# A change to a kernel

A Trainium2 kernel in raw Bass. Each change is traced through the code before it is run; then its result is given, and at the end why.

## The inputs

From the reference program:

~~~python
kernel_name = 'mk_adaln_d2_jaxref_r8_8f4403'
~~~

The reference program's inputs, by name, type and shape:

~~~text
L0_attn_x: float32 [2, 1024, 128]
L0_attn_w_qkv: float32 [384, 128]
L0_attn_w_proj: float32 [128, 128]
L0_attn_b_proj: float32 [128]
L0_attn_lambda_q1: float32 [4]
L0_attn_lambda_k1: float32 [4]
L0_attn_lambda_q2: float32 [4]
L0_attn_lambda_k2: float32 [4]
L0_attn_sub_norm_w: float32 [8]
L0_ffn_Wqkv: float32 [6, 128, 3072]
L0_ffn_q_scale: float32 [6, 64]
L0_ffn_k_scale: float32 [6, 64]
L0_ffn_Wo: float32 [6, 1024, 128]
L0_ffn_ln_g: float32 [6, 128]
L0_ffn_ln_b: float32 [6, 128]
L0_ffn_W1: float32 [6, 128, 682]
L0_ffn_b1: float32 [6, 682]
L0_ffn_W2: float32 [6, 341, 128]
L0_ffn_b2: float32 [6, 128]
L0_c: float32 [2, 128]
L0_wmod: float32 [128, 768]
L1_attn_Wq: float32 [128, 1024]
L1_attn_Wk: float32 [128, 1024]
L1_attn_Wv: float32 [128, 1024]
L1_attn_Wo: float32 [1024, 128]
L1_attn_bo: float32 [128]
L1_ffn_router_indices: int32 [256, 2]
L1_ffn_routing_weights: float32 [256, 8]
L1_ffn_gate_up_proj: float32 [8, 128, 256]
L1_ffn_gate_up_proj_bias: float32 [8, 256]
L1_ffn_down_proj: float32 [8, 128, 128]
L1_ffn_down_proj_bias: float32 [8, 128]
L1_c: float32 [2, 128]
L1_wmod: float32 [128, 768]
~~~

## The kernel

This version passes the check below. Parts that the changes do not touch are left out, as marked.

~~~python
from contextlib import ExitStack
import numpy as np
import concourse.bass as bass
from concourse import mybir
ALU = mybir.AluOpType
ACT = mybir.ActivationFunctionType
AX = mybir.AxisListType
F32 = mybir.dt.float32
BF16 = mybir.dt.bfloat16
I32 = mybir.dt.int32
ds = bass.ds
P = 128
D = 128
BATCHES, N = 2, 1024
TILES_PER_BATCH = N // P
TILES = BATCHES * TILES_PER_BATCH
STATE = BATCHES * (N + 1) + 1
DEPTH = 6
HEADS_B, DH, W = 16, 64, 32
INNER = HEADS_B * DH
MLP = int(D * 4 * 2 / 3)
CHUNKS = ((0, 128), (128, 128), (256, MLP - 256))
QK_SCALE = 8.0
NORM_FLOOR = 1e-12
GROUP = 512
GROUPS = BATCHES * N // GROUP
HEADS_A, HD_A = 16, 4
VD_A = 2 * HD_A
MAPS = BATCHES * HEADS_A * 2
SCALE_A = HD_A ** -0.5
LAMBDA_INIT = 0.8 - 0.6
EPS_A = 1e-5
SHRINK = 2.0 ** -10
CLIP_A = 2.0 ** 66
OVERFLOW_A = 2.0 ** 128 * SHRINK ** 2 / VD_A
TERMS = 6
TERMS_Q = ("hi", "hi", "mid", "mid", "hi", "lo")
TERMS_K = ("hi", "mid", "hi", "mid", "lo", "hi")
RING = 4
PAIRS_A = MAPS // 2
HEADS_C = 16
FLOOR_C = 0.001
EXPERTS = 8
INTER = 128
ROUTED = 256
TOP_K = 2
LIMIT = 7.0
ALPHA = 1.702
# ... lines 49 to 63 left out
def band_constants():
    a = (np.arange(P) % W)[:, None]
    k = np.arange(W)[None, :]
    before = np.where(k >= a, 0.0, -1e30)
    own = np.where(k <= a, 0.0, -1e30)
    band = np.repeat(np.concatenate([before, own], 1)[:, None, :], TILES, 1)
    for b in range(BATCHES):
        band[0:W, b * TILES_PER_BATCH, 0:W] = -1e30
    return np.ascontiguousarray(band.astype(np.float32))
def group_column(n):
    return (n // 2) * (N + 1) + 1 + (n % 2) * GROUP
def layer_norm(nc, tag, res, src, dst, scale, shift, groups, width, eps, update=None, staggered=False):
    mean_mat, ident = res["mean_mat"], res["ident"]
    chunks = width // P
    with nc.cleanup_on_exit(), ExitStack() as ctx:
        def sb(name, shape, dt=F32):
            return ctx.enter_context(nc.sbuf_tensor(tag + name, shape, dt))
        def sem(name):
            return nc.alloc_semaphore(tag + name)
# ... lines 83 to 87 left out
        ps_mean = [ctx.enter_context(nc.psum_tensor(tag + f"ps_mean{i}", [P, 512], F32)) for i in range(2)]
        ps_var = [ctx.enter_context(nc.psum_tensor(tag + f"ps_var{i}", [P, 512], F32)) for i in range(2)]
        ps_spread = [ctx.enter_context(nc.psum_tensor(tag + f"ps_spread{i}", [P, 512], F32)) for i in range(2)]
# ... lines 91 to 122 left out
        def _(act):
            for n in range(len(groups)):
                act.wait_ge(centred_ready, n + 1)
                if n >= 2:
                    act.wait_ge(var_ready, n - 1)
                act.activation(square[n % 2][:], centred[n % 2][:], ACT.Square).then_inc(square_ready, 1)
                act.wait_ge(var_ready, n + 1)
                act.activation(sd[n % 2][:], ps_var[n % 2][:, 0:chunks], ACT.Sqrt, bias=eps).then_inc(sd_ready, 1)
# ... lines 131 to 139 left out
            def centre(n):
                at = groups[n][0]
                dve.wait_ge(mean_ready, n + 1)
                if n >= 2:
                    dve.wait_ge(square_ready, n - 1)
                dve.tensor_tensor(centred[n % 2][:], src[:, at:at + width], ps_mean[n % 2][:, 0:width], ALU.subtract).then_inc(centred_ready, 1)
# ... lines 146 to 164 left out
STATE_GROUPS = [(group_column(n), n // 2) for n in range(GROUPS)]
def load_and_modulate(nc, res, x_in, consts_in, c_in, wmod_in):
    x, ident, mod = res["x"], res["ident"], res["mod"]
    with nc.cleanup_on_exit(), ExitStack() as ctx:
        def sb(name, shape, dt=F32):
            return ctx.enter_context(nc.sbuf_tensor("p_" + name, shape, dt))
        def sem(name):
            return nc.alloc_semaphore("p_" + name)
        tokens = sb("tokens", [P, TILES, D])
        band = sb("band", [P, TILES, 2 * W])
        c_cols = sb("c_cols", [P, 2, BATCHES])
        silu = sb("silu", [P, 2, BATCHES])
# ... lines 177 to 181 left out
        ps_x = [ctx.enter_context(nc.psum_tensor(f"p_ps_x{i}", [P, 512], F32)) for i in range(2)]
        ps_mod = ctx.enter_context(nc.psum_tensor("p_ps_mod", [P, 2, 6, BATCHES], F32))
# ... lines 184 to 195 left out
        def _(sp):
            sp.dma_start(ident[:], consts_in["ident"]).then_inc(ident_in, 16)
            sp.dma_start(tokens[:], x_in.rearrange("b (t p) d -> p (b t) d", p=P)).then_inc(x_loaded, 16)
            sp.dma_start(res["rope_base"][:], consts_in["rope"]).then_inc(consts_loaded, 16)
            sp.dma_start(band[:], consts_in["band"]).then_inc(consts_loaded, 16)
            sp.dma_start(res["causal"][:], consts_in["causal"]).then_inc(consts_loaded, 16)
            sp.dma_start(res["head_mean"][:], consts_in["head_mean"]).then_inc(consts_loaded, 16)
            sp.wait_ge(x_loaded, 16)
            sp.wait_ge(consts_loaded, 64)
        @block.gpsimd
        def _(pool):
            for t in (x, res["y"], res["z"]):
                pool.memset(t[:], 0.0).then_inc(set_up, 1)
            pool.memset(res["mean_mat"][:], 1.0 / D).then_inc(set_up, 1)
            pool.memset(res["eps"][:], 1e-5).then_inc(set_up, 1)
            pool.memset(res["inner_tile"][:], 1.0).then_inc(set_up, 1)
            pool.wait_ge(set_up, 6)
            for b in range(BATCHES):
                pool.memset(res["inner_tile"][:, b * TILES_PER_BATCH:b * TILES_PER_BATCH + 1], 0.0).then_inc(set_up, 1)
        @block.scalar
        def _(act):
            for i in range(2):
                for b in range(BATCHES):
                    act.dma_start(c_cols[:, i, b:b + 1], c_in[i][b].rearrange("(p o) -> p o", o=1)).then_inc(mod_loaded, 16)
                act.dma_start(wmod[i][:], wmod_in[i]).then_inc(mod_loaded, 16)
            act.wait_ge(mod_loaded, 96)
            act.activation(silu[:], c_cols[:], ACT.Silu).then_inc(silu_ready, 1)
# ... lines 223 to 238 left out
        def _(dve):
# ... lines 240 to 244 left out
            dve.wait_ge(consts_loaded, 64)
            dve.tensor_copy(res["band"][:], band[:]).then_inc(steps, 1)
            dve.tensor_copy(res["ident_b"][:], ident[:]).then_inc(steps, 1)
            dve.wait_ge(mod_ready, 1)
            dve.tensor_copy(raw[:], ps_mod[:]).then_inc(steps, 1)
# ... lines 250 to 261 left out
def project_maps(nc, res, h, ins):
    ident = res["ident"]
    terms_q, terms_k, v_aug = res["terms_q"], res["terms_k"], res["v_aug"]
    with nc.cleanup_on_exit(), ExitStack() as ctx:
        def sb(name, shape, dt=F32):
            return ctx.enter_context(nc.sbuf_tensor("q_" + name, shape, dt))
        def sem(name):
            return nc.alloc_semaphore("q_" + name)
# ... lines 270 to 278 left out
        ps_w = ctx.enter_context(nc.psum_tensor("q_ps_w", [P, 4, D], F32))
        ps_qk = [ctx.enter_context(nc.psum_tensor(f"q_ps_qk{i}", [P, GROUP], F32)) for i in range(2)]
        ps_v = [ctx.enter_context(nc.psum_tensor(f"q_ps_v{i}", [P, 4, D], F32)) for i in range(2)]
# ... lines 282 to 316 left out
        def _(pool):
            pool.memset(v_aug[:], 1.0).then_inc(ones_set, 1)
        @block.tensor
        def _(pe):
# ... lines 321 to 325 left out
            for i in range(2):
                for n in range(GROUPS):
                    G = i * GROUPS + n
# ... lines 329 to 378 left out
def join_maps(nc, res):
    x, joined, head_mean, ident = res["x"], res["joined"], res["head_mean"], res["ident"]
    with nc.cleanup_on_exit(), ExitStack() as ctx:
        def sb(name, shape, dt=F32):
            return ctx.enter_context(nc.sbuf_tensor("j_" + name, shape, dt))
        def sem(name):
            return nc.alloc_semaphore("j_" + name)
        CH = GROUP // P
# ... lines 387 to 398 left out
        ps_den = ctx.enter_context(nc.psum_tensor("j_ps_den", [P, 2, CH, HEADS_A], F32))
        ps_inv = ctx.enter_context(nc.psum_tensor("j_ps_inv", [P, 2, GROUP], F32))
        ps_ms = ctx.enter_context(nc.psum_tensor("j_ps_ms", [P, CH, HEADS_A], F32))
        ps_kept = ctx.enter_context(nc.psum_tensor("j_ps_kept", [P, GROUP], F32))
        ps_y = ctx.enter_context(nc.psum_tensor("j_ps_y", [P, GROUP], F32))
# ... lines 404 to 423 left out
        def _(pool):
            pool.memset(eps[:], EPS_A * SHRINK * SHRINK).then_inc(eps_set, 1)
        @block.vector
        def _(dve):
            def invert(n):
                dve.wait_ge(den_turned, n + 1)
                if n >= 2:
                    dve.wait_ge(inv_widened, n - 1)
                dve.reciprocal(inv[n % 2][:], ps_den[:]).then_inc(inv_ready, 1)
# ... lines 433 to 445 left out
            def keep(n):
                dve.wait_ge(rms_ready, n + 1)
                dve.reciprocal(inv_rms[n % 2][:], rms[n % 2][:]).then_inc(inv_rms_ready, 1)
                dve.wait_ge(inv_rms_ready, n + 1)
                if n >= 2:
                    dve.wait_ge(kept_spread, n - 1)
                dve.scalar_tensor_tensor(out=kept[n % 2][:], in0=ps_ms[:].unsqueeze(3).to_broadcast([P, CH, HEADS_A, VD_A]), scalar=OVERFLOW_A,
                                         in1=inv_rms[n % 2][:].unsqueeze(3).to_broadcast([P, CH, HEADS_A, VD_A]),
                                         op0=ALU.is_lt, op1=ALU.mult).then_inc(kept_ready, 1)
            def update(n):
                at = group_column(n)
                dve.wait_ge(gated_ready, n + 1)
                dve.tensor_tensor(x[:, at:at + GROUP], x[:, at:at + GROUP], gated[n % 2][:], ALU.add).then_inc(x_ready, 1)
            invert(0)
            for n in range(GROUPS):
                join(n)
                if n + 1 < GROUPS:
                    invert(n + 1)
                keep(n)
                dve.wait_ge(kept_spread, n + 1)
                if n >= 2:
                    dve.wait_ge(y_ready, n - 1)
                dve.tensor_tensor(normed[n % 2][:], diff[n % 2][:], ps_kept[:], ALU.mult).then_inc(normed_ready, 1)
                if n >= 1:
                    update(n - 1)
            update(GROUPS - 1)
        @block.scalar
        def _(act):
            def widen(n):
                act.wait_ge(inv_ready, n + 1)
                if n >= 2:
                    act.wait_ge(inv_spread, n - 1)
                act.activation(inv_wide[n % 2][:].rearrange("p s c h e -> p (s c h) e"),
                               inv[n % 2][:].rearrange("p s c h -> p (s c h)").unsqueeze(2).to_broadcast([P, 2 * CH * HEADS_A, VD_A]), ACT.Copy).then_inc(inv_widened, 1)
            act.wait_ge(eps_set, 1)
            widen(0)
            for n in range(GROUPS):
                b = n // 2
                act.wait_ge(clipped_ready, n + 1)
                if n >= 2:
                    act.wait_ge(ms_ready, n - 1)
                act.activation(square[n % 2][:], clipped[n % 2][:], ACT.Square, scale=SHRINK).then_inc(square_ready, 1)
                if n + 1 < GROUPS:
                    widen(n + 1)
                act.wait_ge(ms_ready, n + 1)
                if n >= 2:
                    act.wait_ge(inv_rms_ready, n - 1)
                act.activation(rms[n % 2][:], ps_ms[:], ACT.Sqrt, bias=eps[:, 0:1]).then_inc(rms_ready, 1)
                act.wait_ge(y_ready, n + 1)
                if n >= 2:
                    act.wait_ge(x_ready, n - 1)
                act.activation(gated[n % 2][:], ps_y[:], ACT.Identity, scale=res["mod"][:, 0, 2, b:b + 1], bias=res["gated_bias"][:, b:b + 1]).then_inc(gated_ready, 1)
        @block.tensor
        def _(pe):
            head_column = head_mean[:, ::VD_A]
            def denominators_of(n):
                b, lo = n // 2, (n % 2) * GROUP
                if n >= 1:
                    pe.wait_ge(inv_ready, n)
                for side in range(2):
                    for c in range(CH):
                        last_mm = pe.matmul(ps_den[:, side, c, :], joined[b][:, 1, side, lo + P * c:lo + P * c + P], head_column, start=True, stop=True)
                last_mm.then_inc(den_turned, 1)
                pe.wait_ge(inv_widened, n + 1)
                if n >= 1:
                    pe.wait_ge(mean_ready, n)
                for side in range(2):
                    for c in range(CH):
                        last_mm = pe.matmul(ps_inv[:, side, P * c:P * c + P], inv_wide[n % 2][:, side, c].rearrange("p h e -> p (h e)"),
                                            ident[:], start=True, stop=True)
                last_mm.then_inc(inv_spread, 1)
            denominators_of(0)
            for n in range(GROUPS):
                if n + 1 < GROUPS:
                    denominators_of(n + 1)
                pe.wait_ge(square_ready, n + 1)
                if n >= 1:
                    pe.wait_ge(kept_ready, n)
                for c in range(CH):
                    last_mm = pe.matmul(ps_ms[:, c, :], square[n % 2][:, P * c:P * c + P], head_column, start=True, stop=True)
                last_mm.then_inc(ms_ready, 1)
                pe.wait_ge(kept_ready, n + 1)
                if n >= 1:
                    pe.wait_ge(normed_ready, n)
                for c in range(CH):
                    last_mm = pe.matmul(ps_kept[:, P * c:P * c + P], kept[n % 2][:, c].rearrange("p h e -> p (h e)"),
                                        ident[:], start=True, stop=True)
                last_mm.then_inc(kept_spread, 1)
                pe.wait_ge(normed_ready, n + 1)
                if n >= 1:
                    pe.wait_ge(gated_ready, n)
                pe.matmul(ps_y[:], res["w_proj"][:], normed[n % 2][:], start=True, stop=True).then_inc(y_ready, 1)
def attention_maps(nc, res):
    terms_q, terms_k, v_aug, joined, ident = res["terms_q"], res["terms_k"], res["v_aug"], res["joined"], res["ident"]
    ident_b = res["ident_b"]
    with nc.cleanup_on_exit(), ExitStack() as ctx:
        def sb(name, shape, dt=F32):
            return ctx.enter_context(nc.sbuf_tensor("a_" + name, shape, dt))
        def pb(name, shape, dt=F32):
            return ctx.enter_context(nc.psum_tensor("a_" + name, shape, dt))
        def sem(name):
            return nc.alloc_semaphore("a_" + name)
        T8 = TILES_PER_BATCH
        ROWS = HD_A * TERMS
        UNITS = 2 * T8
        LEAD = 9
        HALVES = 4 * T8
        PARTS = 2 * T8
        SLOTS = 18
        EXPS = exp_of(HALVES * PAIRS_A - 1) + 1
        WARM = 24
        WARM_SLOTS = (8,)
        q_op = [sb(f"q_op{i}", [P, N], BF16) for i in range(RING)]
        k_op = [sb(f"k_op{i}", [P, N], BF16) for i in range(RING)]
        expT = sb("expT", [P, SLOTS * 512])
        minus_max = [sb(f"minus_max{i}", [P, 2, 2, T8]) for i in range(2)]
        max_hi = [sb(f"max_hi{i}", [P, 2, T8], BF16) for i in range(2)]
        max_rows = [sb(f"max_rows{i}", [4 * T8, P], BF16) for i in range(2)]
        outT = [sb(f"outT{i}", [P, 512]) for i in range(2)]
        ps_max = [pb(f"ps_max{i}", [P, N]) for i in range(2)]
        ps_scoresT = pb("ps_scoresT", [P, 3 * 512])
        ps_out = pb("ps_out", [P, 512])
        ps_row = ps_scoresT[0:4 * T8, 1024:1024 + P]
        ones_set = sem("ones_set")
        operands_in = [sem(f"operands_in{i}") for i in range(RING)]
        max_scores = sem("max_scores")
        max_taken = sem("max_taken")
        max_hi_ready = sem("max_hi_ready")
        max_lo_ready = sem("max_lo_ready")
        row_turned = sem("row_turned")
        row_held = sem("row_held")
        row_in = [sem(f"row_in{i}") for i in range(RING)]
        scoresT_ready = sem("scoresT_ready")
        exp_ready = sem("exp_ready")
        part_weighed = sem("part_weighed")
        out_held = sem("out_held")
        out_sent = [sem(f"out_sent{i}") for i in range(2)]
        def group(side, copy):
            return 32 * (2 * side + copy)
        def slot_of_unit(u):
            i = u - UNITS - LEAD
            return 4 * (i // 3) + 1 + i % 3
        turn_at = {}
        for p in range(1, PAIRS_A):
            turn_at[(slot_of_unit(UNITS * p + UNITS - 1) + 4) // 2 * 2 + 1] = p
        part_at, w = {}, 0
        for e in range(5, EXPS):
            if w < 3 * (e // 4) + e % 4 - 3 and not (e - 1 in part_at and w % PARTS == 0):
                part_at[e] = w
                w += 1
        left_over = range(w, PARTS * PAIRS_A)
        block = ctx.enter_context(nc.Block())
        @block.sync
        def _(sp):
            def operands(p):
                slot = p % RING
                for side in range(2):
                    for copy in range(2):
                        lo = group(side, copy)
                        sp.dma_start(q_op[slot][lo:lo + ROWS, :], terms_q[2 * p + side]).then_inc(operands_in[slot], 16)
                        sp.dma_start(k_op[slot][lo:lo + ROWS, :], terms_k[2 * p + side]).then_inc(operands_in[slot], 16)
            def rows(p):
                slot = p % RING
                sp.wait_ge(row_held, p + 1)
                for side in range(2):
                    for copy in range(2):
                        lo = group(side, copy) + ROWS
                        sp.dma_start(q_op[slot][lo:lo + 2, :], max_rows[p % 2][2 * T8 * side:2 * T8 * side + 2 * T8, :]).then_inc(row_in[slot], 16)
            def store(p):
                b, head = divmod(p, HEADS_A)
                at = VD_A * head
                sp.wait_ge(out_held, p + 1)
                for side in range(2):
                    for half in range(2):
                        for kind in range(2):
                            lo = group(side, half) + VD_A * kind
                            sp.dma_start(joined[b][at:at + VD_A, kind, side, 512 * half:512 * half + 512],
                                         outT[p % 2][lo:lo + VD_A, :]).then_inc(out_sent[p % 2], 16)
            for p in range(RING - 1):
                sp.wait_ge(ones_set, p + 1)
                operands(p)
            rows(0)
            for p in range(PAIRS_A):
                if p == 0:
                    sp.wait_ge(ones_set, RING)
                else:
                    sp.wait_ge(part_weighed, PARTS * p)
                if p + RING - 1 < PAIRS_A:
                    operands(p + RING - 1)
                if p + 1 < PAIRS_A:
                    rows(p + 1)
                if p >= 1:
                    store(p - 1)
            store(PAIRS_A - 1)
            for done in out_sent:
                sp.wait_ge(done, 128 * PAIRS_A // 2)
        @block.gpsimd
        def _(pool):
            for t in k_op:
                pool.memset(t[:], 1.0).then_inc(ones_set, 1)
            for p in range(PAIRS_A):
                pool.wait_ge(max_taken, UNITS * (p + 1))
                if p >= 2:
                    pool.wait_ge(max_lo_ready, p - 1)
                pool.tensor_copy(max_hi[p % 2][:], minus_max[p % 2][:, :, 0, :]).then_inc(max_hi_ready, 1)
                pool.wait_ge(max_hi_ready, p + 1)
                pool.tensor_tensor(minus_max[p % 2][:, :, 1, :], minus_max[p % 2][:, :, 0, :], max_hi[p % 2][:], ALU.subtract).then_inc(max_lo_ready, 1)
        @block.scalar
        def _(act):
            def row_copy(p):
                act.wait_ge(row_turned, p + 1)
                if p >= 2:
                    act.wait_ge(row_in[(p - 2) % RING], 64 * ((p - 2) // RING + 1))
                act.activation(max_rows[p % 2][:], ps_row, ACT.Copy).then_inc(row_held, 1)
            def out_copy(p):
                act.wait_ge(part_weighed, PARTS * (p + 1))
                if p >= 2:
                    act.wait_ge(out_sent[p % 2], 128 * (p // 2))
                act.activation(outT[p % 2][:], ps_out[:], ACT.Copy).then_inc(out_held, 1)
            row_copy(0)
            for e in range(EXPS):
                first = 3 * (e // 2) + 2 * (e % 2)
                size = min(2 - e % 2, HALVES * PAIRS_A - first)
                end = first + size
                if e in turn_at:
                    row_copy(turn_at[e])
                act.wait_ge(scoresT_ready, end)
                if end > SLOTS:
                    act.wait_ge(part_weighed, 2 * ((end - 1 - SLOTS) // 4 + 1))
                to, at = 512 * (first % SLOTS), 512 * (first % 3)
                act.activation(expT[:, to:to + 512 * size], ps_scoresT[:, at:at + 512 * size], ACT.Exp, scale=SCALE_A).then_inc(exp_ready, 1)
                if e in part_at and part_at[e] % PARTS == PARTS - 1:
                    out_copy(part_at[e] // PARTS)
            out_copy(PAIRS_A - 1)
        @block.tensor
        def _(pe):
            def max_scores_of(u):
                p, qt, side = u // UNITS, u % UNITS // 2, u % 2
                slot = p % RING
                if u % UNITS == 0:
                    pe.wait_ge(operands_in[slot], 128 * (p // RING + 1))
                if u >= 2:
                    pe.wait_ge(max_taken, u - 1)
                for half in range(2):
                    lo = group(side, half)
                    last_mm = pe.matmul(ps_max[u % 2][:, 512 * half:512 * half + 512], q_op[slot][lo:lo + ROWS, P * qt:P * qt + P],
                                        k_op[slot][lo:lo + ROWS, 512 * half:512 * half + 512], start=True, stop=True)
                last_mm.then_inc(max_scores, 1)
            def turn_row(p):
                pe.wait_ge(max_lo_ready, p + 1)
                pe.transpose(ps_row, minus_max[p % 2][:].rearrange("p s k t -> p (s k t)"), ident[:]).then_inc(row_turned, 1)
            def scores(e):
                first = 3 * (e // 2) + 2 * (e % 2)
                for n in range(first, min(first + 2 - e % 2, HALVES * PAIRS_A)):
                    p, kt, side, half = n // HALVES, n % HALVES // 4, 1 - n % 4 // 2, n % 2
                    slot = p % RING
                    lo = group(side, half)
                    if n % HALVES == 0:
                        pe.wait_ge(row_in[slot], 64 * (p // RING + 1))
                    pe.matmul(ps_scoresT[:, 512 * (n % 3):512 * (n % 3) + 512], k_op[slot][lo:lo + ROWS + 2, P * kt:P * kt + P],
                              q_op[slot][lo:lo + ROWS + 2, 512 * half:512 * half + 512], start=True, stop=True).then_inc(scoresT_ready, 1)
            def weigh(w):
                p, kt, part = w // PARTS, w % PARTS // 2, w % 2
                b, head = divmod(p, HEADS_A)
                n = HALVES * p + 4 * kt
                if part == 0:
                    pe.wait_ge(exp_ready, exp_of(n + 3) + 1)
                if w % PARTS == 0 and p >= 1:
                    pe.wait_ge(out_held, p)
                for place, (side, half) in enumerate(((1, 0), (1, 1), (0, 0), (0, 1))):
                    lo = group(side, half)
                    at = 512 * ((n + place) % SLOTS) + 256 * part
                    last_mm = pe.matmul(ps_out[lo:lo + 32, 256 * part:256 * part + 256], v_aug[:, b * T8 + kt, head, :], expT[:, at:at + 256],
                                        start=(kt == 0 and part == 0), stop=(kt == T8 - 1), skip_group_check=True)
                last_mm.then_inc(part_weighed, 1)
            def warm():
                for _ in range(WARM):
                    pe.matmul(ps_scoresT[:, 0:512], ident_b[:], k_op[0][:, 0:512], start=True, stop=True)
            for u in range(UNITS + 2):
                max_scores_of(u)
            turn_row(0)
            for u in range(UNITS + 2, UNITS + LEAD):
                max_scores_of(u)
            pe.wait_ge(row_held, 1)
            u = UNITS + LEAD
            for e in range(EXPS):
                if e % 4 and u < UNITS * PAIRS_A:
                    max_scores_of(u)
                    u += 1
                if e >= 2:
                    pe.wait_ge(exp_ready, e - 1)
                if e in WARM_SLOTS:
                    warm()
                if e in turn_at:
                    turn_row(turn_at[e])
                    pe.wait_ge(row_held, turn_at[e] + 1)
                scores(e)
                if e in part_at:
                    weigh(part_at[e])
            for w in left_over:
                weigh(w)
        @block.vector
        def _(dve):
            for u in range(UNITS * PAIRS_A):
                p, qt, side = u // UNITS, u % UNITS // 2, u % 2
                dve.wait_ge(max_scores, u + 1)
                if u % UNITS == 0 and p >= 2:
                    dve.wait_ge(row_turned, p - 1)
                dve.tensor_reduce(minus_max[p % 2][:, side, 0, qt:qt + 1], ps_max[u % 2][:], AX.X, ALU.max, negate=True).then_inc(max_taken, 1)
def exp_of(n):
    return 2 * (n // 3) + (n % 3 == 2)
def local_blocks(nc, res, wts):
    y, z, ident, ident_b, mean_mat = res["y"], res["z"], res["ident"], res["ident_b"], res["mean_mat"]
    rope_base, band, inner_tile = res["rope_base"], res["band"], res["inner_tile"]
    PAIRS = HEADS_B // 2
    with nc.cleanup_on_exit(), ExitStack() as ctx:
        def sb(name, shape, dt=F32):
            return ctx.enter_context(nc.sbuf_tensor("b_" + name, shape, dt))
        def pb(name, shape, dt=F32):
            return ctx.enter_context(nc.psum_tensor("b_" + name, shape, dt))
        def sem(name):
            return nc.alloc_semaphore("b_" + name)
        w_qkv = sb("w_qkv", [P, 2 * 3 * INNER])
        w_o = sb("w_o", [P, PAIRS, D])
        w_1 = sb("w_1", [P, 2 * MLP])
        w_2 = sb("w_2", [P, 3, D])
        bias_1 = sb("bias_1", [P, 6])
        vecs = sb("vecs", [P, 3])
        head_scale = sb("head_scale", [P, 4, DH])
        rope = sb("rope", [P, 2 * 4 * TILES_PER_BATCH, DH])
        xs = [sb(f"xs{i}", [P, P]) for i in range(2)]
        square_q = sb("square_q", [P, INNER])
        square_k = sb("square_k", [P, INNER])
        rot_q = sb("rot_q", [P, HEADS_B, DH])
        rot_k = sb("rot_k", [P, HEADS_B, DH])
        turned_q = sb("turned_q", [P, HEADS_B, DH])
        turned_k = sb("turned_k", [P, HEADS_B, DH])
        norm2 = sb("norm2", [P, 2 * HEADS_B])
        unused = sb("unused", [P, 1])
        norm = sb("norm", [P, 2 * HEADS_B])
        floored = sb("floored", [P, 2 * HEADS_B])
        inv_norm = sb("inv_norm", [P, 2 * HEADS_B])
        qT = sb("qT", [P, PAIRS, P])
        kT = [sb(f"kT{i}", [P, PAIRS, 2, W + P]) for i in range(2)]
        v = [sb(f"v{i}", [P, INNER]) for i in range(2)]
        v_edge = [sb(f"v_edge{i}", [P, INNER]) for i in range(2)]
        probs = sb("probs", [P, HEADS_B, 2, W])
        row_max = sb("row_max", [P, HEADS_B])
        row_sum = sb("row_sum", [P, HEADS_B])
        inv_sum = sb("inv_sum", [P, HEADS_B])
        packed = sb("packed", [P, HEADS_B, W])
        probsT = sb("probsT", [P, HEADS_B, P])
        edgeT = sb("edgeT", [P, HEADS_B, W])
        ones = sb("ones", [P, HEADS_B])
        outT = sb("outT", [P, PAIRS, P])
        centred = sb("centred", [P, GROUP])
        square_z = sb("square_z", [P, GROUP])
        sd = sb("sd", [P, GROUP // P])
        inv_sd = sb("inv_sd", [P, GROUP // P])
        scaled = sb("scaled", [P, GROUP])
        xn = sb("xn", [P, 2, GROUP])
        gelu = sb("gelu", [P, 3, GROUP])
        gated = sb("gated", [P, 3, GROUP])
        psQ = pb("psQ", [P, INNER])
        psK = pb("psK", [P, INNER])
        psS = pb("psS", [P, INNER])
        psD = [pb(f"psD{i}", [P, 512]) for i in range(2)]
        ps_gate = [psQ[:, 0:512], psQ[:, 512:1024], psK[:, 0:512]]
        ps_up = [psK[:, 512:1024], psS[:, 0:512], psS[:, 512:1024]]
        ps_norm = [psS[:, 512:1024], psD[1][:]]
        ps_y = [psD[0][:], psK[:, 0:512]]
        zeroed = sem("zeroed")
        w_qkv_in = sem("w_qkv_in")
        w_o_in = sem("w_o_in")
        scales_in = sem("scales_in")
        w_mlp_in = sem("w_mlp_in")
        rope_ready = sem("rope_ready")
        xs_ready = sem("xs_ready")
        q_ready = sem("q_ready")
# ... lines 825 to 876 left out
        LAST = DEPTH - 1
        TABLES = 4 * T8
        def tile_at(b, s, lag):
            return (b * T8 + s - lag) % TILES if isinstance(s, int) else b * T8 + s - lag
        def column(t):
            return t * P + t // T8 + 1
        def first_half(l, b):
            return isinstance(l, int) and l == 0 and b == 0
# ... lines 885 to 912 left out
        def _(sp):
            def load_qkv(l, slot):
                at = slot * 3 * INNER
                sp.dma_start(w_qkv[:, ds(at, 3 * INNER)], wts["Wqkv"][ds(l, 1)].rearrange("o p n -> p (o n)")).then_inc(w_qkv_in, 16)
            def load_o(l):
                sp.dma_start(w_o[:], wts["Wo"][ds(l, 1)].rearrange("o (c p) n -> p (o c) n", p=P)).then_inc(w_o_in, 16)
            def load_scales(l):
                for i, name in ((0, "q_scale"), (2, "k_scale")):
                    row = wts[name][ds(l, 1)]
                    sp.dma_start(head_scale[:, i, :], row.to_broadcast([P, DH])).then_inc(scales_in, 16)
                    sp.dma_start(head_scale[:, i + 1, 0:DH // 2], row[:, DH // 2:DH].to_broadcast([P, DH // 2])).then_inc(scales_in, 16)
                    sp.dma_start(head_scale[:, i + 1, DH // 2:DH], row[:, 0:DH // 2].to_broadcast([P, DH // 2])).then_inc(scales_in, 16)
            def load_mlp(l):
                sp.dma_start(w_1[:], wts["W1"][ds(l, 1)].rearrange("o p n -> p (o n)")).then_inc(w_mlp_in, 16)
                w2 = wts["W2"][ds(l, 1)].rearrange("o m n -> (o m) n")
                for c, (lo, size) in enumerate(CHUNKS):
                    sp.dma_start(w_2[0:size, c, :], w2[lo:lo + size, :]).then_inc(w_mlp_in, 16)
                for half in range(2):
                    b1 = wts["b1"][ds(l, 1)].rearrange("o n -> (o n)")
                    for c, (lo, size) in enumerate(CHUNKS):
                        sp.dma_start(bias_1[0:size, 3 * half + c:3 * half + c + 1],
                                     b1[half * MLP + lo:half * MLP + lo + size].rearrange("(p o) -> p o", o=1)).then_inc(w_mlp_in, 16)
                for i, name in enumerate(("ln_g", "ln_b", "b2")):
                    sp.dma_start(vecs[:, i:i + 1], wts[name][ds(l, 1)].rearrange("o p -> p o")).then_inc(w_mlp_in, 16)
            def step(l, b, s, par, lags, ahead=None):
                if 0 in lags:
                    T = l * TILES + b * T8 + s
                    sp.wait_ge(v_held, 2 * T + 2)
                    sp.dma_start(v_edge[par][P - W:P, :], v[1 - par][P - W:P, :]).then_inc(v_edge_in, 16)
# ... lines 942 to 961 left out
        def _(pool):
# ... lines 963 to 974 left out
            def tokens_of(t, par):
                pool.tensor_copy(xs[par][:], y[:, ds(column(t), P)]).then_inc(xs_ready, 1)
            def tables(l):
                pool.wait_ge(scales_in, 16 * 6 * (l + 1))
                for i in range(4):
                    pool.tensor_tensor(rope[:, ds(l % 2 * TABLES + i * T8, T8), :], rope_base[:, i],
                                       head_scale[:, i:i + 1, :].to_broadcast([P, T8, DH]), ALU.mult).then_inc(rope_ready, 1)
            def middle(l, b):
                if b == 1 and not (isinstance(l, int) and l == LAST):
                    tables(l + 1)
            def step(l, b, s, par, lags, ahead=None):
                T = l * TILES + b * T8 + s
                def add(rot, turned, parts, added):
                    pool.wait_ge(parts, 2 * T + 2)
                    pool.tensor_tensor(turned[:], rot[:], turned[:], ALU.add).then_inc(added, 1)
                def unit(rot, turned, added, ready, used, lo):
                    pool.wait_ge(added, T + 1)
                    pool.wait_ge(inv_norm_ready, T + 1)
                    pool.wait_ge(used, 2 * T)
                    pool.tensor_tensor(rot[:], turned[:], inv_norm[:, lo:lo + HEADS_B].unsqueeze(2).to_broadcast([P, HEADS_B, DH]),
                                       ALU.mult).then_inc(ready, 1)
# ... lines 996 to 1031 left out
        def _(act):
            act.wait_ge(zeroed, 10)
            def norm_start(l, b, n):
                G = l * GROUPS + 2 * b + n
                act.wait_ge(centred_ready, G + 1)
                act.wait_ge(var_ready, G)
                act.activation(square_z[:], centred[:], ACT.Square).then_inc(square_z_ready, 1)
            def norm_end(l, b, n):
                G = l * GROUPS + 2 * b + n
                act.wait_ge(var_ready, G + 1)
                act.activation(sd[:], ps_norm[n][:, 0:4], ACT.Sqrt, bias=res["eps"][:, 0:1]).then_inc(sd_ready, 1)
                act.wait_ge(scaled_ready, G + 1)
                act.activation(xn[:, n, :], scaled[:], ACT.Identity, bias=vecs[:, 1:2]).then_inc(xn_ready, 1)
            def step(l, b, s, par, lags, ahead=None):
                T = l * TILES + b * T8 + s
# ... lines 1047 to 1077 left out
                def out_copy(half):
                    act.wait_ge(wo_ready, T - 2)
                    act.wait_ge(out_half, 2 * (T - 2) + half + 1)
                    act.activation(outT[:, 4 * half:4 * half + 4, :].rearrange("p a b -> p (a b)"), psD[half][:], ACT.Copy).then_inc(outT_held, 1)
# ... lines 1082 to 1102 left out
            def mlp(l, b, begun, ended):
                for n in range(2):
                    G = l * GROUPS + 2 * b + n
                    act.wait_ge(gated_ready, 3 * G)
                    for c, (lo, size) in enumerate(CHUNKS):
                        act.wait_ge(gate_ready, 3 * G + c + 1)
                        act.activation(gelu[0:size, c, :], ps_gate[c][0:size, :], ACT.Gelu, bias=bias_1[0:size, 3 + c:4 + c]).then_inc(gelu_ready, 1)
                    if n == 0:
                        norm_start(l, b, 1)
                        norm_end(l, b, 1)
            stream(act, step, None, mlp)
        @block.tensor
        def _(pe):
            pe.wait_ge(zeroed, 10)
            def mean(l, b, n, ended):
                at = group_column(2 * b + n)
                pe.wait_ge(z_ready, ended)
                pe.matmul(ps_norm[n], mean_mat[:], z[:, at:at + GROUP], start=True, stop=True).then_inc(mean_ready, 1)
            def variance(l, b, n):
                G = l * GROUPS + 2 * b + n
                pe.wait_ge(centred_ready, G + 1)
                pe.wait_ge(square_z_ready, G + 1)
                for c in range(GROUP // P):
                    last_mm = pe.matmul(ps_norm[n][:, c:c + 1], square_z[:, P * c:P * c + P], mean_mat[:, 0:1], start=True, stop=True)
                last_mm.then_inc(var_ready, 1)
            def spread(l, b, n):
                pe.wait_ge(inv_sd_ready, l * GROUPS + 2 * b + n + 1)
                for c in range(GROUP // P):
                    last_mm = pe.matmul(ps_norm[n][:, P * c:P * c + P], inv_sd[:, c:c + 1].to_broadcast([P, P]), ident[:], start=True, stop=True)
                last_mm.then_inc(spread_ready, 1)
            def step(l, b, s, par, lags, ahead=None):
                T = l * TILES + b * T8 + s
# ... lines 1135 to 1137 left out
                def turn(src, unit, held, done):
                    pe.wait_ge(unit, T)
                    for half in range(2):
                        if held is not None:
                            pe.wait_ge(held, 2 * (T - 1) + half + 1)
                        for pair in range(4 * half, 4 * half + 4):
                            last_mm = pe.transpose(psD[half][:, P * (pair % 4):P * (pair % 4) + P],
                                                   src[:, 2 * pair:2 * pair + 2, :].rearrange("p a b -> p (a b)"), ident[:])
                        last_mm.then_inc(done, 1)
                def project(ps, ready, used, squared, lo):
                    pe.wait_ge(used, 2 * T)
                    pe.wait_ge(squared, T)
                    for half in range(2):
                        last_mm = pe.matmul(ps[:, 512 * half:512 * half + 512], xs[par][:],
                                            w_qkv[:, ds(w_at + lo + 512 * half, 512)], start=True, stop=True)
                    last_mm.then_inc(ready, 1)
# ... lines 1154 to 1166 left out
                if 1 in lags:
                    if 2 in lags:
                        pe.wait_ge(z_ready, T - 2)
                    for half in range(2):
                        pe.matmul(psS[:, 512 * half:512 * half + 512].rearrange("p (a b) -> p a b", b=2 * W), ident_b[:],
                                  band[:, ds(tile_at(b, s, 1), 1), :].to_broadcast([P, 8, 2 * W]), start=True, stop=False, skip_group_check=True)
                    pe.wait_ge(qT_held, 2 * T)
                    pe.wait_ge(kT_old, T)
# ... lines 1175 to 1237 left out
            def mlp(l, b, begun, ended):
# ... lines 1239 to 1246 left out
                for n in range(2):
                    G = l * GROUPS + 2 * b + n
# ... lines 1249 to 1271 left out
        def _(dve):
            dve.wait_ge(zeroed, 10)
            def centre(l, b, n):
                G = l * GROUPS + 2 * b + n
                at = group_column(2 * b + n)
                dve.wait_ge(mean_ready, G + 1)
                dve.wait_ge(scaled_ready, G)
                dve.wait_ge(square_z_ready, G)
                dve.tensor_tensor(centred[:], z[:, at:at + GROUP], ps_norm[n], ALU.subtract).then_inc(centred_ready, 1)
            def invert(l, b, n):
                G = l * GROUPS + 2 * b + n
                dve.wait_ge(sd_ready, G + 1)
                dve.wait_ge(spread_ready, G)
                dve.reciprocal(inv_sd[:], sd[:]).then_inc(inv_sd_ready, 1)
            def scale(l, b, n):
                G = l * GROUPS + 2 * b + n
                dve.wait_ge(spread_ready, G + 1)
                dve.wait_ge(xn_ready, G)
                dve.scalar_tensor_tensor(out=scaled[:], in0=centred[:], scalar=vecs[:, 0:1], in1=ps_norm[n], op0=ALU.mult, op1=ALU.mult).then_inc(scaled_ready, 1)
            def step(l, b, s, par, lags, ahead=None):
                T = l * TILES + b * T8 + s
                def rotary_cos(ps, rot, parts, halfT, tab):
                    dve.wait_ge(halfT, 2 * T)
                    dve.tensor_tensor(rot[:], ps[:].rearrange("p (h d) -> p h d", d=DH),
                                      rope[:, ds(l % 2 * TABLES + tab * T8 + s, 1), :].to_broadcast([P, HEADS_B, DH]), ALU.mult).then_inc(parts, 1)
                def rotary_sin(ps, turned, parts, tab):
                    swapped = ps[:].rearrange("p (h s d) -> p h s d", s=2, d=DH // 2)[:, :, ::-1, :]
                    table = rope[:, ds(l % 2 * TABLES + (tab + 1) * T8 + s, 1), :].to_broadcast([P, HEADS_B, DH]).rearrange("p h (s d) -> p h s d", s=2)
                    dve.tensor_tensor(turned[:].rearrange("p h (s d) -> p h s d", s=2), swapped, table, ALU.mult).then_inc(parts, 1)
                def squared_norm(squares, squared, lo):
                    dve.wait_ge(squared, T + 1)
                    dve.tensor_reduce(norm2[:, lo:lo + HEADS_B], squares[:].rearrange("p (h d) -> p h d", d=DH), AX.X, ALU.add).then_inc(norm2_ready, 1)
# ... lines 1304 to 1341 left out
                def add_projection():
                    dve.wait_ge(wo_ready, T - 1)
                    at = column(tile_at(b, s, 2))
                    dve.tensor_tensor(z[0:64, ds(at, P)], y[0:64, ds(at, P)], psS[0:64, 0:P], ALU.add)
                    dve.tensor_tensor(z[64:P, ds(at + 1, P)], y[64:P, ds(at + 1, P)], psS[64:P, 0:P], ALU.add).then_inc(z_ready, 1)
# ... lines 1347 to 1365 left out
            def mlp(l, b, begun, ended):
                for n in range(2):
                    G = l * GROUPS + 2 * b + n
# ... lines 1369 to 1387 left out
def linear_attention(nc, res, h, wts, before):
    x, ident, causal, mod = res["x"], res["ident"], res["causal"], res["mod"]
    PAIRS = HEADS_C // 2
    AUG = DH + 1
    with nc.cleanup_on_exit(), ExitStack() as ctx:
        def sb(name, shape, dt=F32):
            return ctx.enter_context(nc.sbuf_tensor("c_" + name, shape, dt))
        def pb(name, shape, dt=F32):
            return ctx.enter_context(nc.psum_tensor("c_" + name, shape, dt))
        def sem(name):
            return nc.alloc_semaphore("c_" + name)
# ... lines 1399 to 1419 left out
            def _(sp):
                for i, (to, name) in enumerate(((w_q, "L1_attn_Wq"), (w_k, "L1_attn_Wk"), (w_v, "L1_attn_Wv"))):
                    sp.dma_start(to[:], wts[name]).then_inc(loaded[i], 16)
                sp.dma_start(w_o[:], wts["L1_attn_Wo"].rearrange("(c p) n -> p c n", p=P)).then_inc(loaded[3], 16)
                sp.dma_start(bias_o[:], wts["L1_attn_bo"].rearrange("(p o) -> p o", o=1)).then_inc(bias_in, 16)
# ... lines 1425 to 1451 left out
        def column(turn, par):
            return par * (N + 1) + 1 + turn * P
        def peeled(step):
            def run(eng):
                step(eng, 0, 0, (0,), False)
                step(eng, 0, 1, (0, 1), False)
                with eng.Fori(1, TILES // 2) as turn:
                    step(eng, turn, 0, (0, 1, 2), True)
                    step(eng, turn, 1, (0, 1, 2), True)
                step(eng, TILES // 2, 0, (1, 2), True)
                step(eng, TILES // 2, 1, (2,), True)
            return run
        block = ctx.enter_context(nc.Block())
        @block.gpsimd
        def _(pool):
            for t in kT + state:
                pool.memset(t[:], 0.0).then_inc(cleared, 1)
            for t in v:
                pool.memset(t[:], 1.0).then_inc(ones_set, 1)
            def step(eng, turn, par, lags, steady):
                g = 2 * turn + par
                if 2 in lags:
                    eng.wait_ge(gated_ready, g - 1)
                    at = column(turn - 1, par)
                    eng.tensor_tensor(x[:, ds(at, P)], x[:, ds(at, P)], gated[:], ALU.add).then_inc(x_ready, 1)
            peeled(step)(pool)
# ... lines 1478 to 1577 left out
        def _(dve):
# ... lines 1579 to 1581 left out
            def normalise(eng, T, j, par):
                eng.wait_ge(out_ready, 4 * T + j + 1)
                sums = ps_out[j % 2][:, 0:4 * AUG].rearrange("p (h e) -> p h e", e=AUG)
                eng.reciprocal(inv[j % 2][:], sums[:, :, DH]).then_inc(inv_ready, 1)
                eng.wait_ge(inv_ready, 4 * T + j + 1)
                eng.tensor_tensor(attn[par][:, 4 * j:4 * j + 4, :], sums[:, :, 0:DH],
                                  inv[j % 2][:].unsqueeze(2).to_broadcast([P, 4, DH]), ALU.mult).then_inc(attn_ready, 1)
            def step(eng, turn, par, lags, steady):
                g = 2 * turn + par
                prev = 1 - par
                T = g - 1
# ... lines 1593 to 1634 left out
def experts(nc, res, h, wts, before):
    x, ident = res["x"], res["ident"]
    PARTS = ROUTED // P
    tokens = slice(1, 1 + ROUTED)
    with nc.cleanup_on_exit(), ExitStack() as ctx:
        def sb(name, shape, dt=F32):
            return ctx.enter_context(nc.sbuf_tensor("d_" + name, shape, dt))
        def pb(name, shape, dt=F32):
            return ctx.enter_context(nc.psum_tensor("d_" + name, shape, dt))
        def sem(name):
            return nc.alloc_semaphore("d_" + name)
# ... lines 1646 to 1667 left out
            def _(sp):
                sp.dma_start(chosen_i[:], wts["L1_ffn_router_indices"].rearrange("(c p) k -> p c k", p=P)).then_inc(loaded, 16)
                sp.dma_start(router[:], wts["L1_ffn_routing_weights"].rearrange("(c p) e -> p c e", p=P)).then_inc(loaded, 16)
                sp.dma_start(bias_rows[:], wts["L1_ffn_gate_up_proj_bias"]).then_inc(loaded, 16)
                sp.dma_start(bias_out[:], wts["L1_ffn_down_proj_bias"]).then_inc(loaded, 16)
                sp.dma_start(w_in[:], wts["L1_ffn_gate_up_proj"].rearrange("e p n -> p e n")).then_inc(w_loaded[0], 16)
                sp.dma_start(w_out[:], wts["L1_ffn_down_proj"].rearrange("e p n -> p e n")).then_inc(w_loaded[1], 16)
# ... lines 1675 to 1699 left out
        def _(pool):
            for e in range(EXPERTS):
                pool.memset(numbers[:, e:e + 1], float(e)).then_inc(numbers_set, 1)
            for e in range(EXPERTS):
                s = e % 2
                pool.wait_ge(up1_ready, e + 1)
                pool.wait_ge(weighted_ready, e + 1)
                if e >= 2:
                    pool.wait_ge(out_ready, e - 1)
                pool.tensor_tensor(inter[s][:], up1[s][:], weighted[s][:], ALU.mult).then_inc(inter_ready, 1)
# ... lines 1710 to 1744 left out
        def _(act):
            for e in range(EXPERTS):
                act.wait_ge(gate_held, e + 1)
                if e >= 2:
                    act.wait_ge(weighted_ready, e - 1)
                act.activation(silu[e % 2][:], gate[e % 2][:], ACT.Silu, scale=ALPHA).then_inc(silu_ready, 1)
# ... lines 1751 to 1789 left out
def store(nc, res, out):
    x, ident = res["x"], res["ident"]
    with nc.cleanup_on_exit(), ExitStack() as ctx:
        rows = [ctx.enter_context(nc.sbuf_tensor(f"o_rows{n}", [P, 4, D], F32)) for n in range(GROUPS)]
        ps_rows = [ctx.enter_context(nc.psum_tensor(f"o_ps_rows{n}", [P, 4, D], F32)) for n in range(GROUPS)]
        turned = nc.alloc_semaphore("o_turned")
        held = nc.alloc_semaphore("o_held")
        sent = nc.alloc_semaphore("o_sent")
        block = ctx.enter_context(nc.Block())
        @block.tensor
        def _(pe):
            for n in range(GROUPS):
                for c in range(4):
                    at = group_column(n) + P * c
                    last_mm = pe.transpose(ps_rows[n][:, c, :], x[:, at:at + P], ident[:])
                last_mm.then_inc(turned, 1)
        @block.vector
        def _(dve):
            for n in range(GROUPS):
                dve.wait_ge(turned, n + 1)
                dve.tensor_copy(rows[n][:], ps_rows[n][:]).then_inc(held, 1)
        @block.sync
        def _(sp):
            for n in range(GROUPS):
                b, lo = n // 2, (n % 2) * GROUP
                sp.wait_ge(held, n + 1)
                sp.dma_start(out[b, lo:lo + GROUP, :].rearrange("(c p) d -> p c d", p=P), rows[n][:]).then_inc(sent, 16)
            sp.wait_ge(sent, 16 * GROUPS)
def build(nc, ins, consts, out):
    terms_q = nc.dram_tensor("terms_q", [MAPS, HD_A * TERMS, N], BF16).ap()
    terms_k = nc.dram_tensor("terms_k", [MAPS, HD_A * TERMS, N], BF16).ap()
    with ExitStack() as ctx:
        def sb(name, shape, dt=F32):
            return ctx.enter_context(nc.sbuf_tensor(name, shape, dt))
        res = {
            "x": sb("x", [P, STATE]), "y": sb("y", [P, STATE]), "z": sb("z", [P, STATE]),
            "mod": sb("mod", [P, 2, 6, BATCHES]),
            "ident": sb("ident", [P, P]), "ident_b": sb("ident_b", [P, P], BF16),
            "mean_mat": sb("mean_mat", [P, P]), "head_mean": sb("head_mean", [P, P]),
            "causal": sb("causal", [P, P]), "eps": sb("eps", [P, 1]),
            "rope_base": sb("rope_base", [P, 4, TILES_PER_BATCH, DH]), "band": sb("band", [P, TILES, 2 * W], BF16),
            "inner_tile": sb("inner_tile", [P, TILES]),
        }
# ... lines 1833 to 1835 left out
        with ExitStack() as inner:
            def sb_a(name, shape, dt=F32):
                return inner.enter_context(nc.sbuf_tensor(name, shape, dt))
# ... lines 1839 to 1846 left out
        def norm_1a():
            layer_norm(nc, "n1a_", res, res["x"], res["z"], mod[:, 1, 1, :], mod[:, 1, 0, :], STATE_GROUPS, GROUP, res["eps"][:, 0:1],
                       update=(y, mod[:, 0, 5, :]))
        def norm_1b():
            layer_norm(nc, "n1b_", res, res["x"], y, mod[:, 1, 4, :], mod[:, 1, 3, :], [(1, 0)], ROUTED, res["eps"][:, 0:1])
# ... lines 1852 to 1854 left out
INPUTS = (
# ... lines 1856 to 1863 left out
def shape_constants():
    same = np.kron(np.eye(HEADS_A), np.ones((VD_A, VD_A)))
    return {
        "ident": np.eye(P, dtype=np.float32),
        "rope": rotary_constants(),
        "band": band_constants(),
        "causal": np.triu(np.ones((P, P), np.float32)),
        "head_mean": (same / VD_A).astype(np.float32),
    }
def kernel(**inputs):
# ... lines 1874 to 1877 left out
    for name in INPUTS:
        arrays[name] = np.ascontiguousarray(inputs[name])
        ins[name] = nc.dram_tensor(name, list(arrays[name].shape), mybir.dt.from_np(arrays[name].dtype), kind="ExternalInput").ap()
    for name, value in shape_constants().items():
        arrays["const_" + name] = value
        consts[name] = nc.dram_tensor("const_" + name, list(value.shape), F32, kind="ExternalInput").ap()
    out = nc.dram_tensor("out", [BATCHES, N, D], F32, kind="ExternalOutput").ap()
# ... lines 1885 to 1888 left out
~~~

## The check

Each version is built for the chip and then run in the instruction-level simulator with its race detector on. The run must end, and the outputs must be finite and agree with the reference within bounds. A version can fail by a data race, a semaphore race, a deadlock, NaN or inf, wrong values, a read of memory that it has not written, or a refusal by the build. The simulator fills memory that was never written with NaN and refuses most reads of bytes that still belong to an earlier tile.

## Change 1, to the kernel above

~~~diff
--- before.py
+++ after.py
@@ -553,8 +553,8 @@
         PARTS = 2 * T8
         SLOTS = 18
         EXPS = exp_of(HALVES * PAIRS_A - 1) + 1
-        WARM = 24
-        WARM_SLOTS = (8,)
+        WARM = 8
+        WARM_SLOTS = range(8, EXPS, 22)
         q_op = [sb(f"q_op{i}", [P, N], BF16) for i in range(RING)]
         k_op = [sb(f"k_op{i}", [P, N], BF16) for i in range(RING)]
         expT = sb("expT", [P, SLOTS * 512])
~~~

### Trace

1. Hunk, in `attention_maps`: `WARM` goes from 24 to 8, and `WARM_SLOTS` from `(8,)` to `range(8, EXPS, 22)`. It touches how many matmuls `warm()` issues and at which `e`. Each one writes `ps_scoresT[:, 0:512]` and reads `ident_b` and `k_op[0][:, 0:512]`. No semaphore, shape or allocation changes.

2. Sizes. MAPS = 2*16*2 = 64, so PAIRS_A = 32. T8 = 8 gives UNITS = 16, HALVES = 32 and PARTS = 16. EXPS = exp_of(1023)+1 = 683. The slots are 8, 30, 52, ..., 668. The membership test `if e in WARM_SLOTS` works on a range.

3. Does the extra write to bank 0 of `ps_scoresT` hit an unread score? Exp `e` starts at `first = 3 * (e // 2) + 2 * (e % 2)`, so even exps read banks 0 and 1, and odd exps read bank 2. All slots are even because 8 and 22 are even. At e = 30 the PE has passed `pe.wait_ge(exp_ready, e - 1)` = 29, so exps 0 to 28 have completed, and exp 28 was the last reader of bank 0. Exp 29 reads bank 2 only. `scores(30)` then overwrites bank 0 with `start=True`. This closes, and the warm values never reach an output.

4. Does `ps_row` collide? It sits at columns 1024 onward, which is bank 2, and `warm` does not touch that bank. Closed.

5. Operand legality: `ident_b` is [P, P] BF16 and `k_op[0][:, 0:512]` is BF16, giving 512 fp32 columns, one bank. It is the same instruction as before. All 128 partitions of `k_op[0]` are set by `pool.memset(t[:], 1.0)`, so no byte is unwritten.

6. Who else writes `k_op[0]`? `operands(p)` does for every p with p % RING = 0: p = 0, 4, 8, ..., 28, through `sp.dma_start(k_op[slot][lo:lo + ROWS, :], ...)`, with lo = 0, 32, 64, 96 and ROWS = 24. At e = 8 only `operands(0)` has been issued, and the PE waited for it at u = 0 with `pe.wait_ge(operands_in[slot], 128 * (p // RING + 1))`. Slot 8 is safe provided `operands(4)` has not been issued yet.

7. When is `operands(4)` issued? SP reaches it at loop p = 1, after `sp.wait_ge(part_weighed, PARTS * p)` = 16. That increment comes from `weigh(15)`. Running the `part_at` loop: e = 5,6,7 take w = 0,1,2; e = 9,10,11 take 3,4,5; 13,14,15 take 6,7,8; 17,18,19 take 9,10,11; 21,22,23 take 12,13,14; e = 25 takes w = 15. So `part_weighed` reaches 16 after the weigh at e = 25, and SP may then start eight DMAs, four of them into `k_op[0]`. Slot 8 lies before this point, which is why the old single slot is safe.

8. Does the PE wait for those DMAs before the warm at e = 30? Its wait on `operands_in[0]` for 256 comes with `max_scores_of(64)`. The counter `u` starts at 25 and rises at each e with e % 4 nonzero: 23 such values in 1..30, so u = 48 after the call at e = 30. Unit 64 is not yet reached.

9. Could another wait order them indirectly? `turn_at` gives p = 1 at e = 13 and p = 2 at e = 35, so no turn lies between 25 and 30. The `row_in` wait for p = 1 is at e = 21 and for p = 2 at e = 42. `exp_ready` 29 comes from ScalarE, whose waits are on `part_weighed`, `scoresT_ready`, `row_turned`, and earlier `row_in`/`out_sent` values; none carries completion of `operands(4)`. In the other direction, SP's wait on `part_weighed` 16 precedes the warm matmuls at e = 30, so nothing holds the DMA until they have read.

10. So at e = 30 eight matmuls read partitions 0..23, 32..55, 64..87, 96..119 of `k_op[0]`, columns 0..511, while the DMA for pair 4 writes the same bytes. The Trainium skill says that DMA ordering comes from the completion semaphore, with the data landed only at the full count; no such wait stands here.

11. Deadlock: no wait was added, and the added matmuls carry no increment, so counts stay intact. Finite values: the results are discarded.

12. Weighing: bank 0, operand legality and semaphore counts hold. The unordered read of `k_op[0]` against the slot-0 refill exists on every schedule from e = 30. Forecast: the race detector reports a data race there.

Verdict before the run: it fails with a data race (chance of passing: 4 in 100).

### Result

The version failed with a data race.

~~~text
RaceCondition: Single-core race (core 0)
READ(a_k_op0) without proper synchronization with prior op WRITE(a_k_op0) that updates a_operands_in0 to 160, but this READ only waited on a_operands_in0 >= 128 since its last clear or decrement (356 increments before that are not counted). The prior op is SDMA packets on HWDGE queue of SP (qSPDynamicHW) engines 0,1,2,3,4,5,6,7,8,9,10,11 (#94 on engine 0).
Prior Instruction I-595 :  SP DMACopy out=[dt.bfloat16@a_k_op0_set:[[1024, 24], [1, 1024]]] in=[dt.bfloat16@terms_k_set+196608:[[1024, 24], [1, 1024]]] queue=qSPDynamicHW mode=Copy oob_is_err=True cce_op=AluOpType.bypass single_packet=False ant_dge_precooked=True  update:S[a_operands_in0]+=16
Current Instruction I-4003 :  PE Matmult wait:S[a_exp_ready]>=29 out=[dt.float32@a_ps_scoresT_set:[[1536, 128], [1, 512]]] in=[dt.bfloat16@a_k_op0_set:[[1024, 128], [1, 512]], dt.bfloat16@ident_b_set:[[128, 128], [1, 128]]] start_tensor_calc=True stop_tensor_calc=True tile_size=(128, 128) tile_position=(0, 0) 
~~~

## Trying a fix

Step 10 found this. `exp_ready` >= 29 places the PE read at e = 30; offset 196608 is map 8, so pair 4, side 0. Its K copy raises `operands_in[0]` to 160 while PE has waited only for 128. Warm-up needs a bf16 operand that nothing refills.

~~~diff
--- before.py
+++ after.py
@@ -721,5 +721,5 @@
             def warm():
                 for _ in range(WARM):
-                    pe.matmul(ps_scoresT[:, 0:512], ident_b[:], k_op[0][:, 0:512], start=True, stop=True)
+                    pe.matmul(ps_scoresT[:, 0:512], ident_b[:], res["band"][:, 0:8, :].rearrange("p t w -> p (t w)"), start=True, stop=True)
             for u in range(UNITS + 2):
                 max_scores_of(u)
~~~

`res["band"]` is a 128-partition BF16 tensor, written in `load_and_modulate` just before `ident_b` by the same engine, and no printed line of `attention_maps` writes it. Eight tiles of 64 give 512 contiguous columns. Its 0 and -1e30 values stay finite under the identity, and `scores(e)` overwrites bank 0. No wait, count or allocation changes. The remaining risk is a left-out line, such as the ordering after the setup block; it looks small. Chance of passing: 94 in 100.

The patched version passed the check.

The pass confirms that the slot-0 refill was the only fault the check met; the patched version was not run on a chip. The patch cures it: `warm()` no longer reads `k_op[0]`, and every slot stays, with no wait added. It gives up only the attention keys as warm-up data. A PE wait on the refill's full count before each later warm-up would also order the pair (not run).

## Why change 1 failed

The rule is in the code and the message: a reader of DMA-filled bytes must be ordered, directly or indirectly, after their completion, or the refill after the reader. The old single slot, e = 8, had the second kind of order: the refill waits for `part_weighed` increments that the PE makes after that warm-up.

On a chip the torn values would be discarded: every slot is even, and `scores(e)` overwrites the same bank 0 with `start=True` before an exp reads it. The printed code points to a checker-only objection (not run).

The trace in hindsight. Steps 7 to 10 decided it, and they hold: the first refill is released by the weigh at e = 25, and neither the unit counter nor an indirect wait covers its completion at e = 30. The PE reaches unit 64, and with it the direct wait, only at e = 53.

The fault named is the only one the runs showed, and the patched version does not have it.

To carry over. When an operand read for throwaway work is repeated later in a loop, check each new trip against the refills of that buffer: the reader must be ordered, directly or indirectly, after the refill's completion, or the refill after the reader. A constant operand avoids both.
